# A change to a kernel

A Trainium2 kernel in raw Bass. Each change is traced through the code before it is run; then its result is given, and at the end why.

## The inputs

From the reference program:

~~~python
kernel_name = 'mk_prb_d1_jaxref_r4_49d362'
~~~

The reference program's inputs, by name, type and shape:

~~~text
L0_attn_x: float32 [4, 512, 512]
L0_attn_Win: float32 [2048, 512]
L0_attn_Wconv: float32 [1024, 1, 4]
L0_attn_bconv: float32 [1024]
L0_attn_Wx: float32 [160, 1024]
L0_attn_Wdt: float32 [1024, 128]
L0_attn_bdt: float32 [1024]
L0_attn_Wout: float32 [512, 1024]
L0_attn_A_log: float32 [1024, 16]
L0_attn_D: float32 [1024]
L0_ffn_w_gating: float32 [2, 512, 2048]
L0_ffn_w_linear: float32 [2048, 512]
~~~

## The kernel

This version passes the check below. Parts that the changes do not touch are left out, as marked.

~~~python
from contextlib import ExitStack
# ... lines 2 to 7 stand in the diff
ALU = mybir.AluOpType
ACT = mybir.ActivationFunctionType
P = 128
B, L, H = 4, 512, 512
DI, N, TAPS, R = 1024, 16, 4, 128
HID = 2048
T = B * L
HT = H // P
LT = L // P
KU = DI // P
EPS = 1e-5
FP8_MAX = 240.0
Z_CAP = 30.0
C_TAP, C_BCONV, C_BDT, C_D, NCOL = 0, 4, 5, 6, 7
CHUNK = 2048
CHUNKS = (2 * H // P * HID + HID // P * H) // CHUNK
# ... lines 24 to 30 stand in the diff
FFN_UNITS, MOST = len(HIDS), max(HIDS)
GATE = {4: 8, 5: 0, 6: 8, 7: 4}
OUT_A = {4: 12, 5: 10, 6: 0, 7: 0}
OUT_A_ADDED = {(5, 6): 0, (6, 5): 1, (6, 9): 2, (7, 9): 3}
LIN = {4: (), 5: ((0, 6),), 6: ((1, 4), (2, 12)), 7: ((3, 8),)}
# ... lines 36 to 38 left out
def build(nc, x, xT, win_hs, win_gate, wdt, wx, cols, alog, wffn, wout, outT):
    dram = [nc.dram_tensor(name, shape, dt, kind="Internal").ap() for name, shape, dt in (
        ("xnT_d", [B, P, HT * L], F32), ("xn8_d", [B, P, HT * L], U8), ("unit_d", [B * KU, P, 3 * L], F32),
        ("bc_d", [B, 2 * N, L], F32), ("w8_d", [CHUNKS, P, CHUNK], U8))]
# ... lines 43 to 51 stand in the diff
            return ctx.enter_context(nc.sbuf_tensor(name, shape, dt))
        def ps(name, shape):
# ... lines 54 to 79 stand in the diff
        bc_ps = ps("bc_ps", [P, L])
        z_bank = [ps("z_ps", [P, L]), dt_ps, bc_ps]
        ident_zero, ident_ready = sem("ident_zero"), sem("ident_ready")
        const_loaded, alog_loaded, neg_a_ready = sem("const_loaded"), sem("alog_loaded"), sem("neg_a_ready")
        x_loaded, x_rest_loaded = sem("x_loaded"), sem("x_rest_loaded")
# ... lines 85 to 158 stand in the diff
            links = [0]
            def link(ins, base=0):
                links[0] += 1
                ins.then_inc(dve_done, 1)
# ... lines 163 to 169 stand in the diff
                link(ins)
                var, dev, r, step = (a[:, first:last] for a in (vare, sd, rstd, newton))
                nc.vector.tensor_scalar(var, moments[:, first:last, 1], EPS, None, ALU.add).then_inc(var_ready, 1)
                dve.wait_ge(sd_ready, n)
                link(nc.vector.reciprocal(r, dev))
                link(nc.vector.tensor_tensor(step, r, r, ALU.mult))
# ... lines 176 to 200 stand in the diff
                    for back in range(1, TAPS):
                        ins = nc.vector.scalar_tensor_tensor(
                            out=conv[:, k % 2, back:L], in0=proj[k % 3][:, 0:L - back],
                            scalar=cols_sb[:, k, C_TAP + TAPS - 1 - back:C_TAP + TAPS - back],
                            in1=conv[:, k % 2, back:L], op0=ALU.mult, op1=ALU.add)
# ... lines 206 to 221 stand in the diff
                    if k >= 3:
                        dve.wait_ge(dt_ready, b * KU + k - 2 + KU)
                    nc.vector.tensor_scalar(soft[:, k % 3, :], z_bank[k % 3][:, :], cols_sb[:, k, C_BDT:C_BDT + 1], Z_CAP,
                                            ALU.add, ALU.min).then_inc(z_ready, 1)
                capped(0)
# ... lines 227 to 238 stand in the diff
                for h in range(first, last):
# ... lines 240 to 260 stand in the diff
                        act.wait_ge(hs_ready, b * KU + k - 1)
                    nc.scalar.activation(conv[:, k % 2, :], proj[k % 3][:, :], ACT.Identity,
                                         bias=cols_sb[:, k, C_BCONV:C_BCONV + 1],
                                         scale=cols_sb[:, k, C_TAP + TAPS - 1:C_TAP + TAPS]).then_inc(tap_ready, 1)
                def silu(k):
                    act.wait_ge(conv_ready, b * KU + k + 1)
                    act.wait_ge(du_ready, b * KU + k + 1)
# ... lines 268 to 273 stand in the diff
                    nc.scalar.activation(hsd[:, k % 2, :], hs[:, k, :], ACT.Copy,
                                         scale=cols_sb[:, k, C_D:C_D + 1]).then_inc(hsd_ready, 1)
# ... lines 276 to 299 stand in the diff
                for h in range(first, last):
                    if h == 0:
                        pe.wait_ge(xn_ready, b + 1)
                    pe.wait_ge(xnT_ready, b * HT + h + 1)
# ... lines 304 to 349 stand in the diff
        for c in range(4):
            pieces[1 + after + c].append((name, h, c))
    if k < FFN_UNITS:
        for i in range(2 * HIDS[k]):
# ... lines 354 to 360 left out
        for h, after in LIN[k]:
# ... lines 362 to 364 left out
def bank_plan():
# ... lines 366 to 369 left out
                order.append((k, "back", 0))
            order += [(k, name, h) for name, h, c in pieces if c == 0]
    plan = {}
    for n, group in enumerate(order):
# ... lines 374 to 380 stand in the diff
        def sb(name, shape, dt=F32):
            return ctx.enter_context(nc.sbuf_tensor(name, shape, dt))
        def ps(name, shape):
# ... lines 384 to 391 stand in the diff
        xn8 = sb("xn8_b", [P, HT, L], U8)
        wout_sb = sb("wout_sb", [P, KU, H])
        wlin = sb("wlin", [P, HID // P, H], U8)
        wffn = sb("wffn", [P, 2, MOST, HT, 2, P], U8)
        y2 = sb("y2", [P, KU, L])
        sg = sb("sg", [P, 2, L])
        dbu = sb("dbu", [P, SLOTS, L])
        early = sb("early", [P, EARLY, L])
        prod = sb("prod", [P, PRODS, L])
        gate_bf = sb("gate_bf", [P, MOST, L], BF16)
        up_bf = sb("up_bf", [P, MOST, L], BF16)
        act8 = sb("act8", [P, HID // P, L], U8)
        ffn_bf = sb("ffn_bf", [P, L], BF16)
        acc = sb("acc", [P, HT, L])
        y_t = sb("y_t", [P, L])
        da = [ps(f"da{i}", [P, L]) for i in range(SLOTS)]
# ... lines 408 to 414 stand in the diff
        wffn_loaded = [sem(f"wffn_loaded{i}") for i in range(2)]
        xnT_loaded, xn8_loaded = sem("xnT_loaded"), sem("xn8_loaded")
        acc_loaded = [sem(f"acc_loaded{h}") for h in range(HT)]
        out_stored = [sem(f"out_stored{h}") for h in range(HT)]
        da_ready, dbu_ready, scanned = sem("da_ready"), sem("dbu_ready"), sem("scanned")
        prod_ready, prod_used = sem("prod_ready"), sem("prod_used")
        y_t_ready, back_mm, y2_ready = sem("y_t_ready"), sem("back_mm"), sem("y2_ready")
        gate_mm, sg_ready = sem("gate_mm"), sem("sg_ready")
        ffn_mm, ffn_copied, gelu_ready = sem("ffn_mm"), sem("ffn_copied"), sem("gelu_ready")
        act_bf_ready, act8_ready = sem("act_bf_ready"), sem("act8_ready")
        lin_mm, lin_copied, lin_added = sem("lin_mm"), sem("lin_copied"), sem("lin_added")
        out_a_mm, out_a_added = sem("out_a_mm"), sem("out_a_added")
        out_b_mm, out_b_added = sem("out_b_mm"), sem("out_b_added")
        waited = sem("waited_b")
        block = ctx.enter_context(nc.Block())
# ... lines 430 to 433 left out
        def bank_read(b, k, name, at):
            if name == "ffn":
                return ffn_copied, ffn_groups(b, k) + at + 1
# ... lines 437 to 442 left out
            return {"lin": lin_copied, "out_a": out_a_added}[name], b * HT + at + 1
        def unit_loads(b, k):
            return b * (16 * KU // 2) + 16 * (k // 2) + 16
        def run_units(eng, body):
            for k in range(HT):
                body(0, k, True)
            with eng.Fori(0, B - 1) as b:
                for k in range(HT, KU):
                    body(b, k, False)
                for k in range(HT):
                    body(b + 1, k, False)
            for k in range(HT, KU):
                body(B - 1, k, False)
        def row(tensor, n):
            return tensor[bass.ds(n, 1), :, :].rearrange("o p n -> p (o n)")
        @block.sync
        def _(sp):
            def wait(semaphore, value):
                sp.wait_ge(semaphore, value)
                sp.sem_inc(waited, 1)
            def load_unit(u, slot):
                sp.dma_start(unit[:, slot, :, :].rearrange("p w l -> p (w l)"), row(unit_d, u)).then_inc(unit_loaded[slot], 16)
            def load_wgate(k):
# ... lines 466 to 472 stand in the diff
                    tile = sum(HIDS[:k]) + j
                    sp.dma_start(wffn[:, k % 2, j, :, :, :].rearrange("p h s c -> p (h s c)"),
                                 w8_d[tile // 2, :, tile % 2 * (CHUNK // 2):(tile % 2 + 1) * (CHUNK // 2)]).then_inc(wffn_loaded[k % 2], 16)
            def load_xnT(b):
                sp.dma_start(xnT[:, :, :].rearrange("p k l -> p (k l)"), row(xnT_d, b)).then_inc(xnT_loaded, 16)
            def load_xn8(b):
                sp.dma_start(xn8[:, :, :].rearrange("p k l -> p (k l)"), row(xn8_d, b)).then_inc(xn8_loaded, 16)
            def load_acc(b, h):
                sp.dma_start(acc[:, h, :], xT[h * P:(h + 1) * P, bass.ds(b * L, L)]).then_inc(acc_loaded[h], 16)
            def store_out(b, h):
# ... lines 483 to 494 stand in the diff
                    load_xnT(0)
            load_unit(1, 1)
            load_wgate(1)
            load_wffn(1)
            sp.dma_start(wlin[:, :, :].rearrange("p (c k) h -> p c (k h)", c=4),
                         w8_d[HID // P // 2:CHUNKS, :, :].rearrange("c p n -> p c n")).then_inc(const_loaded, 16)
            sp.dma_start(wout_sb[:, :, :], wout).then_inc(const_loaded, 16)
            for h in range(HT):
                load_acc(0, h)
            def loads(b, k, opening):
                u = b * KU + k
                last_batch = isinstance(b, int) and not opening
                if not (opening and k == 0) and not (last_batch and k == KU - 1):
                    wait(da_ready, u * N)
                    wait(dbu_ready, u * N)
                    wait(prod_used, u * N - N + 1 + PRODS)
                    load_unit(u + 1, (k + 1) % 2)
                    wait(gate_mm, u)
                    load_wgate((k + 1) % KU)
                if k < FFN_UNITS - 1 and not (opening and k == 0):
                    wait(ffn_mm, ffn_groups(b, k))
# ... lines 516 to 550 left out
        def _(act):
# ... lines 552 to 554 left out
            def body(b, k, opening):
# ... lines 556 to 558 left out
                for n in range(N):
                    if n == EARLY and not first:
                        act.wait_ge(gate_mm, u)
                        nc.scalar.activation(sg[:, before % 2, :], mm[plan[(before, "gate", 0)][0]][:, :], ACT.Silu).then_inc(sg_ready, 1)
                        if before < FFN_UNITS:
                            act.wait_ge(ffn_copied, ffn_groups(b, k))
                            tiles = gate_bf[:, 0:HIDS[before], :]
# ... lines 566 to 576 left out
                    if k < FFN_UNITS and 0 <= n - 6 < 2 * HIDS[k]:
# ... lines 578 to 581 left out
                        nc.scalar.activation((gate_bf, up_bf)[s][:, j, :], mm[plan[(k, "ffn", n - 6)][0]][:, :],
                                             ACT.Copy).then_inc(ffn_copied, 1)
                    if (k, n) in LIN_COPIED:
# ... lines 585 to 587 left out
                        nc.scalar.activation(ffn_bf[:, :], mm[plan[(LIN_MADE[h], "lin", h)][0]][:, :], ACT.Copy).then_inc(lin_copied, 1)
            nc.scalar.preload_act_table_set("natural_log_exp_and_others")
            run_units(act, body)
            act.wait_ge(gate_mm, B * KU)
            nc.scalar.activation(sg[:, (KU - 1) % 2, :], mm[plan[(KU - 1, "gate", 0)][0]][:, :], ACT.Silu).then_inc(sg_ready, 1)
            sum_of(B * KU - 1)
        @block.gpsimd
        def _(pool):
# ... lines 596 to 599 left out
            def body(b, k, opening):
                u = b * KU + k
                for n in range(N):
                    if n == 0:
                        pool.wait_ge(unit_loaded[k % 2], unit_loads(b, k))
                    if k == 0 and n % NS == 0:
# ... lines 606 to 612 stand in the diff
                        add_lin(b - 1, HT - 1)
            pool.sem_inc(lin_added, 1)
            run_units(pool, body)
            add_lin(B - 1, HT - 1)
        @block.vector
        def _(dve):
            def times_c(b, k, n):
                u = b * KU + k
                dve.wait_ge(scanned, u * N + n + 1)
# ... lines 622 to 628 stand in the diff
                nc.vector.tensor_tensor(y2[:, k, :], bank[:, :], sg[:, k % 2, :], ALU.mult).then_inc(y2_ready, 1)
            def add_first_half(b, h):
                dve.wait_ge(acc_loaded[h], b * 16 + 16)
                dve.wait_ge(out_a_mm, b * HT + h + 1)
                nc.vector.tensor_tensor(acc[:, h, :], mm[plan[(HT + h, "out_a", h)][0]][:, :], acc[:, h, :],
                                        ALU.add).then_inc(out_a_added, 1)
            def add_second_half(b, h, bank):
                dve.wait_ge(out_b_mm, b * HT + h + 1)
                dve.wait_ge(lin_added, b * HT + h + 2)
                nc.vector.tensor_tensor(acc[:, h, :], bank[:, :], acc[:, h, :], ALU.add).then_inc(out_b_added, 1)
            def body(b, k, opening):
                u = b * KU + k
                first = opening and k == 0
                for n in range(N):
                    dve.wait_ge(da_ready, u * N + n + 1)
                    dve.wait_ge(dbu_ready, u * N + n + 1)
                    if n < EARLY and not (first and n < SLOTS):
                        dve.wait_ge(prod_ready, u * N - SLOTS + n + 1)
                    nc.vector.tensor_tensor_scan(da[n % SLOTS][:, :], da[n % SLOTS][:, :] if n >= EARLY else early[:, n, :], dbu[:, n % SLOTS, :], 0.0,
                                                 ALU.mult, ALU.add).then_inc(scanned, 1)
                    if n > 0:
                        times_c(b, k, n - 1)
                    elif k > 0:
                        times_c(b, k - 1, N - 1)
                    elif not opening:
                        times_c(b - 1, KU - 1, N - 1)
                    if n == 3 and 1 <= k < HT and not opening:
                        add_second_half(b - 1, k - 1, mm[plan[(k - 1, "out_b", k - 1)][0]])
                    if n == 4 and 1 <= k <= FFN_UNITS:
                        tiles = gate_bf[:, 0:HIDS[k - 1], :]
                        dve.wait_ge(gelu_ready, b * FFN_UNITS + k)
                        nc.vector.tensor_tensor(tiles, tiles, up_bf[:, 0:HIDS[k - 1], :], ALU.mult).then_inc(act_bf_ready, 1)
                    if n == 5 and 1 <= k <= FFN_UNITS:
                        dve.wait_ge(act_bf_ready, b * FFN_UNITS + k)
                        dve.sem_inc(waited, 1)
                        nc.vector.tensor_scalar(act8[:, sum(HIDS[:k - 1]):sum(HIDS[:k]), :].bitcast(FP8), gate_bf[:, 0:HIDS[k - 1], :],
                                                FP8_MAX, -FP8_MAX, ALU.min, ALU.max, saturate=False).then_inc(act8_ready, 1)
                    if n == 6 and not first:
                        gated(u - 1, (k - 1) % KU, mm[plan[(k, "back", 0)][0]])
                    if (k, n) in OUT_A_ADDED:
                        add_first_half(b, OUT_A_ADDED[k, n])
                    if n == N - 1 and k == HT - 1 and not opening:
                        add_second_half(b - 1, k, mm[plan[(k, "out_b", k)][0]])
# ... lines 672 to 677 left out
        def _(pe):
            def back(u, bank):
                pe.wait_ge(y_t_ready, u + 1)
                for t in range(LT):
                    ins = nc.tensor.transpose(bank[:, t * P:(t + 1) * P], y_t[:, t * P:(t + 1) * P], ident[:, :])
# ... lines 683 to 686 left out
            def take_bank(b, k, group, opening):
                bank, befores = plan[(k,) + group]
# ... lines 689 to 695 left out
            def beside(b, k, piece, opening):
# ... lines 697 to 699 left out
                if name == "ffn":
# ... lines 701 to 705 left out
                    bank = take_bank(b, k, (name, h), opening)
                    pe.sem_inc(waited, 1)
                    for f in range(HT):
                        ins = nc.tensor.matmul(bank[:, :], wffn[:, k % 2, j, f, s, :].bitcast(FP8), xn8[:, f, :].bitcast(FP8),
# ... lines 710 to 714 left out
                bank = group_bank[name]
                if name == "gate":
# ... lines 717 to 720 left out
                    ins = nc.tensor.matmul(bank[:, :], wgate[:, k % 2, c * P:(c + 1) * P], xnT[:, c, :],
                                           start=(c == 0), stop=(c == 3))
                    done = gate_mm
                elif name == "lin":
# ... lines 725 to 728 left out
                    for i in range(4 * c, 4 * c + 4):
                        ins = nc.tensor.matmul(bank[:, :], wlin[:, i, h * P:(h + 1) * P].bitcast(FP8), act8[:, i, :].bitcast(FP8),
                                               start=(i == 0), stop=(i == HID // P - 1))
                    done = lin_mm
                elif name == "out_a":
# ... lines 734 to 736 left out
                    ins = project_out(bank, h, c, 0)
                    done = out_a_mm
                else:
                    if c == 0:
                        pe.wait_ge(y2_ready, b * KU)
                    ins = project_out(bank, h, KU // 2 + c, KU // 2)
# ... lines 743 to 745 left out
            def body(b, k, opening):
                u = b * KU + k
                first = opening and k == 0
                before, *after = pe_pieces(k)
                for piece in before:
                    beside(b, k, piece, opening)
                pe.wait_ge(unit_loaded[k % 2], unit_loads(b, k))
                if not first:
                    pe.wait_ge(y_t_ready, u)
                for t in range(LT):
                    nc.tensor.matmul(yT[:, t * P:(t + 1) * P], unit[:, k % 2, 2, t * P:(t + 1) * P], ident[:, :],
                                     start=(t == 0), stop=False, is_transpose=True, skip_group_check=True)
                if not first:
                    back(u - 1, take_bank(b, k, ("back", 0), opening))
                for n, pieces in enumerate(after):
                    pe.wait_ge(prod_ready, u * N + n + 1)
                    for t in range(LT):
                        ins = nc.tensor.matmul(yT[:, t * P:(t + 1) * P], prod[:, n % PRODS, t * P:(t + 1) * P], ident[:, :],
                                               start=False, stop=(n == N - 1), is_transpose=True, skip_group_check=True)
                    ins.then_inc(prod_used, 1)
                    for piece in pieces:
                        beside(b, k, piece, opening)
# ... lines 768 to 775 left out
            for h in range(HT):
# ... lines 777 to 780 left out
                for c in range(KU // 2, KU):
                    ins = project_out(mm[(h + 1) % 3], h, c, KU // 2)
                ins.then_inc(out_b_mm, 1)
def kernel(L0_attn_x, L0_attn_Win, L0_attn_Wconv, L0_attn_bconv, L0_attn_Wx, L0_attn_Wdt, L0_attn_bdt,
# ... lines 785 to 790 left out
    win_hs = win[0].transpose(3, 0, 2, 1).reshape(P, KU, HT * P)
    win_gate = win[1].transpose(0, 3, 2, 1).reshape(KU, P, HT * P)
    wdt = np.asarray(L0_attn_Wdt).T
    wx = np.asarray(L0_attn_Wx).reshape(R + 2 * N, KU, P).transpose(2, 1, 0)
    columns = [np.asarray(L0_attn_Wconv).reshape(DI, TAPS)]
    columns += [np.asarray(a).reshape(DI, 1) for a in (L0_attn_bconv, L0_attn_bdt, L0_attn_D)]
    cols = np.concatenate(columns, 1).reshape(KU, P, NCOL).transpose(1, 0, 2)
    alog = np.asarray(L0_attn_A_log).reshape(KU, P, N).transpose(1, 0, 2)
# ... lines 799 to 802 left out
    wout = np.asarray(L0_attn_Wout).reshape(H, KU, P).transpose(2, 1, 0)
# ... lines 804 to 810 left out
    outT = nc.dram_tensor("out", (H, T), F32, kind="ExternalOutput").ap()
# ... lines 812 to 814 left out
~~~

## The check

Each version is built for the chip and then run in the instruction-level simulator with its race detector on. The run must end, and the outputs must be finite and agree with the reference within bounds. A version can fail by a data race, a semaphore race, a deadlock, NaN or inf, wrong values, a read of memory that it has not written, or a refusal by the build. The simulator fills memory that was never written with NaN and refuses most reads of bytes that still belong to an earlier tile.

## Change 1, to the kernel above

~~~diff
--- before.py
+++ after.py
@@ -2,6 +2,7 @@
 import concourse.bass as bass
 from concourse import mybir
 F32 = mybir.dt.float32
+F32R = mybir.dt.float32r
 BF16 = mybir.dt.bfloat16
 FP8 = mybir.dt.float8e4
 U8 = mybir.dt.uint8
@@ -24,7 +25,9 @@
 CHUNKS_PER_B = CHUNKS // B
 NS = 2
 G = N // NS
+G_AHEAD = 6
 SLOTS = 4
+DTS = 4
 EARLY = 5
 PRODS = 8
 HIDS = (3, 3, 3, 3, 4)
@@ -43,9 +46,11 @@
     with ExitStack() as both:
         ident = both.enter_context(nc.sbuf_tensor("ident", [P, P], F32))
         neg_a = both.enter_context(nc.sbuf_tensor("neg_a", [P, KU, N], F32))
-        block_a(nc, x, win_hs, wx, wdt, cols, alog, wffn, ident, neg_a, dram)
-        block_b(nc, xT, win_gate, wout, outT, ident, neg_a, dram)
-def block_a(nc, x, win_hs, wx, wdt, cols, alog, wffn, ident, neg_a, dram):
+        b_all = [both.enter_context(nc.sbuf_tensor(f"b_all{g}", [P, NS, L], F32)) for g in range(G_AHEAD)]
+        b_loaded = [both.enter_context(nc.semaphore(f"b_loaded{g}")) for g in range(G)]
+        block_a(nc, x, win_hs, wx, wdt, cols, alog, wffn, ident, neg_a, b_all, b_loaded, dram)
+        block_b(nc, xT, win_gate, wout, outT, ident, neg_a, b_all, b_loaded, dram)
+def block_a(nc, x, win_hs, wx, wdt, cols, alog, wffn, ident, neg_a, b_all, b_loaded, dram):
     xnT_d, xn8_d, unit_d, bc_d, w8_d = dram
     with ExitStack() as ctx:
         def sb(name, shape, dt=F32):
@@ -54,26 +59,34 @@
             return ctx.enter_context(nc.psum_tensor(name, shape, F32))
         def sem(name):
             return ctx.enter_context(nc.semaphore(name))
-        x_all = sb("x_all", [P, B * LT, H])
+        x_rest = sb("x_rest", [P, (B - 1) * LT, H])
         stats = sb("stats", [P, B * LT, 6])
         moments = sb("moments", [P, B * LT, 2])
         vare, sd, rstd, newton = (sb(n, [P, B * LT]) for n in ("vare", "sd", "rstd", "newton"))
         xn = sb("xn", [P, LT, H])
         xnT = sb("xnT", [P, HT, L])
-        xn8 = sb("xn8", [P, HT * L], U8)
+        xnT_hi = sb("xnT_hi", [P, HT, L], F32R)
+        xnT_lo = sb("xnT_lo", [P, HT, L], F32R)
+        xn8 = sb("xn8", [P, HT, L], U8)
         cols_sb = sb("cols_sb", [P, KU, NCOL])
-        win_sb = sb("win_sb", [P, KU, HT * P])
+        win_sb = sb("win_sb", [P, 2, HT * P])
+        win_hi = sb("win_hi", [P, KU, HT * P], F32R)
+        win_lo = sb("win_lo", [P, KU, HT * P], F32R)
         wx_sb = sb("wx_sb", [P, KU, R + 2 * N])
+        wx_hi = sb("wx_hi", [P, KU, R + 2 * N], F32R)
+        wx_lo = sb("wx_lo", [P, KU, R + 2 * N], F32R)
         wdt_sb = sb("wdt_sb", [P, DI])
         conv = sb("conv", [P, 2, L])
         hs = sb("hs", [P, KU, L])
+        hs_hi = sb("hs_hi", [P, 2, L], F32R)
+        hs_lo = sb("hs_lo", [P, 2, L], F32R)
         hsd = sb("hsd", [P, 2, L])
         dtin = sb("dtin", [P, L])
         bc = sb("bc", [2 * N, L])
         soft = sb("soft", [P, 3, L])
-        dt_du = sb("dt_du", [P, 2, 2, L])
-        wf = sb("wf", [P, CHUNKS_PER_B, CHUNK])
-        w8 = sb("w8", [P, CHUNKS_PER_B, CHUNK], U8)
+        dt_du = sb("dt_du", [P, DTS, 2, L])
+        wf = sb("wf", [P, CHUNK])
+        w8 = sb("w8", [P, CHUNK], U8)
         tp = [ps(f"tp{i}", [P, L]) for i in range(2)]
         proj = [ps(f"proj{i}", [P, L]) for i in range(3)]
         dt_ps = ps("dt_ps", [P, L])
@@ -85,74 +98,108 @@
         var_ready, sd_ready = sem("var_ready"), sem("sd_ready")
         xn_ready, xn_used = sem("xn_ready"), sem("xn_used")
         tp_ready, xnT_ready, xnT_stored = sem("tp_ready"), sem("xnT_ready"), sem("xnT_stored")
-        xn8_ready, xn8_stored = sem("xn8_ready"), sem("xn8_stored")
-        wf_loaded = [sem(f"wf_loaded{i}") for i in range(CHUNKS_PER_B)]
-        w8_ready = sem("w8_ready")
-        w8_stored = [sem(f"w8_stored{i}") for i in range(CHUNKS_PER_B)]
+        xn8_stored = sem("xn8_stored")
+        wf_loaded, w8_ready, w8_stored = sem("wf_loaded"), sem("w8_ready"), sem("w8_stored")
+        win_loaded, win_split = [sem(f"win_loaded{i}") for i in range(2)], sem("win_split")
+        win_hi_ready, wx_hi_ready, wx_split = sem("win_hi_ready"), sem("wx_hi_ready"), sem("wx_split")
+        lo_ready = sem("lo_ready")
+        hs_hi_ready, hs_lo_ready, ssm_summed = sem("hs_hi_ready"), sem("hs_lo_ready"), sem("ssm_summed")
         proj_ready, tap_ready, conv_ready, hs_ready = sem("proj_ready"), sem("tap_ready"), sem("conv_ready"), sem("hs_ready")
         hsd_ready, hsd_stored = sem("hsd_ready"), [sem(f"hsd_stored{i}") for i in range(2)]
-        ssm_ready, ssm_copied, bc_stored = sem("ssm_ready"), sem("ssm_copied"), sem("bc_stored")
+        ssm_copied, bc_stored = sem("ssm_copied"), sem("bc_stored")
         dt_mm, z_ready, exp_done, soft_ready = sem("dt_mm"), sem("z_ready"), sem("exp_done"), sem("soft_ready")
         dt_ready, du_ready = sem("dt_ready"), sem("du_ready")
-        dt_du_stored = [sem(f"dt_du_stored{i}") for i in range(2)]
+        dt_du_stored = [sem(f"dt_du_stored{i}") for i in range(DTS)]
         dve_done = sem("dve_done")
         waited = sem("waited")
         block = ctx.enter_context(nc.Block())
         def row(tensor, n):
             return tensor[bass.ds(n, 1), :, :].rearrange("o p n -> p (o n)")
+        def run_batches(eng, body):
+            with eng.Fori(0, B - 1) as b:
+                body(b, False)
+            body(B - 1, True)
         @block.sync
         def _(sp):
             def wait(semaphore, value):
                 sp.wait_ge(semaphore, value)
                 sp.sem_inc(waited, 1)
-            for b in range(B):
-                sp.dma_start(x_all[:, b * LT:(b + 1) * LT, :], x[b * L:(b + 1) * L, :].rearrange("(t p) h -> p t h", p=P)
+            def load_x(b):
+                tiles = x_rest[:, (b - 1) * LT:b * LT, :] if b else xn[:, :, :]
+                sp.dma_start(tiles, x[b * L:(b + 1) * L, :].rearrange("(t p) h -> p t h", p=P)
                              ).then_inc(x_rest_loaded if b else x_loaded, 16)
-                if b == 0:
-                    sp.dma_start(win_sb[:, :, :], win_hs).then_inc(const_loaded, 16)
+            def load_chunk(c):
+                sp.dma_start(wf[:, :], row(wffn, c)).then_inc(wf_loaded, 16)
+            load_x(0)
+            for k in range(KU):
+                if k == 2:
                     sp.dma_start(cols_sb[:, :, :], cols).then_inc(const_loaded, 16)
                     sp.dma_start(wx_sb[:, :, :], wx).then_inc(const_loaded, 16)
                     sp.dma_start(wdt_sb[:, :], wdt).then_inc(const_loaded, 16)
-            sp.dma_start(neg_a[:, :, :], alog).then_inc(alog_loaded, 16)
-            with sp.Fori(0, B) as b:
-                for i in range(CHUNKS_PER_B):
-                    wait(w8_ready, b * CHUNKS_PER_B + i + 1)
-                    sp.dma_start(wf[:, i, :], row(wffn, b * CHUNKS_PER_B + i)).then_inc(wf_loaded[i], 16)
+                    sp.dma_start(neg_a[:, :, :], alog).then_inc(alog_loaded, 16)
+                if k >= 2:
+                    sp.wait_ge(win_split, k - 1)
+                sp.dma_start(win_sb[:, k % 2, :], win_hs[:, k, :]).then_inc(win_loaded[k % 2], 16)
+            for b in range(1, B):
+                load_x(b)
+            load_chunk(0)
+            def body(b, last):
+                def chunk(i):
+                    c = b * CHUNKS_PER_B + i
+                    wait(w8_ready, c + 1)
+                    sp.dma_start(row(w8_d, c), w8[:, :]).then_inc(w8_stored, 16)
+                    if not (last and i == CHUNKS_PER_B - 1):
+                        load_chunk(c + 1)
                 wait(xnT_ready, b * HT + HT + 2)
                 sp.dma_start(row(xnT_d, b), xnT[:, :, :].rearrange("p k l -> p (k l)")).then_inc(xnT_stored, 16)
-                wait(xn8_ready, b + 2)
-                sp.dma_start(row(xn8_d, b), xn8[:, :]).then_inc(xn8_stored, 16)
-                for i in range(CHUNKS_PER_B):
-                    wait(w8_ready, b * CHUNKS_PER_B + i + 1 + CHUNKS_PER_B)
-                    sp.dma_start(row(w8_d, b * CHUNKS_PER_B + i), w8[:, i, :]).then_inc(w8_stored[i], 16)
+                sp.dma_start(row(xn8_d, b), xn8[:, :, :].rearrange("p k l -> p (k l)")).then_inc(xn8_stored, 16)
+                if last:
+                    sp.wait_ge(bc_stored, 32)
+                    for g in range(len(b_all)):
+                        sp.dma_start(b_all[g][:, :, :].rearrange("p n l -> p (n l)"),
+                                     bc_d[0:1, g * NS:(g + 1) * NS, :].rearrange("o n l -> o (n l)").broadcast_to([P, NS * L])
+                                     ).then_inc(b_loaded[g], 16)
                 for k in range(KU):
                     wait(hsd_ready, b * KU + k + 2)
                     sp.dma_start(row(unit_d, b * KU + k)[:, 2 * L:3 * L], hsd[:, k % 2, :]).then_inc(hsd_stored[k % 2], 16)
+                    if k in (1, 4):
+                        chunk(k // 3)
                 wait(ssm_copied, b + 1)
                 sp.dma_start(row(bc_d, b), bc[:, :]).then_inc(bc_stored, 16)
+                chunk(2)
                 for k in range(KU):
                     wait(du_ready, b * KU + k + 1 + KU)
-                    sp.dma_start(row(unit_d, b * KU + k)[:, 0:2 * L], dt_du[:, k % 2, :, :].rearrange("p w l -> p (w l)")
-                                 ).then_inc(dt_du_stored[k % 2], 16)
-            for stored in [xnT_stored, xn8_stored, bc_stored] + w8_stored:
+                    sp.dma_start(row(unit_d, b * KU + k)[:, 0:2 * L], dt_du[:, k % DTS, :, :].rearrange("p w l -> p (w l)")
+                                 ).then_inc(dt_du_stored[k % DTS], 16)
+            run_batches(sp, body)
+            for stored in (xnT_stored, xn8_stored, bc_stored):
                 wait(stored, 16 * B + 16)
-            for stored in hsd_stored + dt_du_stored:
+            wait(w8_stored, 16 * CHUNKS + 16)
+            for stored in hsd_stored:
                 wait(stored, 16 * B * (KU // 2) + 16)
+            for stored in dt_du_stored:
+                wait(stored, 16 * B * (KU // DTS) + 16)
         @block.gpsimd
         def _(pool):
             nc.gpsimd.memset(ident[:, :], 0.0).then_inc(ident_zero, 1)
             pool.wait_ge(ident_zero, 1)
             nc.gpsimd.affine_select(out=ident[:, :], in_=ident[:, :], compare_op=ALU.not_equal, fill=1.0,
                                     base=0, pattern=[[-1, P]], channel_multiplier=1).then_inc(ident_ready, 1)
-            with pool.Fori(0, B) as b:
-                pool.wait_ge(xnT_ready, b * HT + HT + 2)
-                pool.wait_ge(xn8_stored, b * 16 + 16)
-                pool.sem_inc(waited, 1)
-                nc.gpsimd.tensor_copy(xn8[:, :].bitcast(FP8), xnT[:, :, :].rearrange("p k l -> p (k l)"),
-                                      saturate=False).then_inc(xn8_ready, 1)
+            for k in range(KU):
+                pool.wait_ge(win_hi_ready, k + 1)
+                nc.gpsimd.tensor_tensor(win_lo[:, k, :], win_sb[:, k % 2, :], win_hi[:, k, :], ALU.subtract).then_inc(win_split, 1)
+                if k == 2:
+                    pool.wait_ge(wx_hi_ready, 1)
+                    nc.gpsimd.tensor_tensor(wx_lo[:, :, :], wx_sb[:, :, :], wx_hi[:, :, :], ALU.subtract).then_inc(wx_split, 1)
+            def body(b, last):
+                for k in range(KU):
+                    pool.wait_ge(hs_hi_ready, b * KU + k + 1)
+                    pool.wait_ge(ssm_summed, b * KU + k + 1)
+                    nc.gpsimd.tensor_tensor(hs_lo[:, k % 2, :], hs[:, k, :], hs_hi[:, k % 2, :], ALU.subtract).then_inc(hs_lo_ready, 1)
                 for k in range(KU):
                     pool.wait_ge(dt_ready, b * KU + k + 1 + KU)
-                    nc.gpsimd.tensor_tensor(dt_du[:, k % 2, 1, :], dt_du[:, k % 2, 0, :], hs[:, k, :], ALU.mult).then_inc(du_ready, 1)
+                    nc.gpsimd.tensor_tensor(dt_du[:, k % DTS, 1, :], dt_du[:, k % DTS, 0, :], hs[:, k, :], ALU.mult).then_inc(du_ready, 1)
+            run_batches(pool, body)
         @block.vector
         def _(dve):
             STATS_LINKS, CONV_LINKS = 6, 2
@@ -163,7 +210,7 @@
                 dve.wait_ge(dve_done, base + links[0])
             def layernorm(first, last, n):
                 for t in range(first, last):
-                    ins = nc.vector.bn_stats(out=stats[:, t, :], in_=x_all[:, t, :])
+                    ins = nc.vector.bn_stats(out=stats[:, t, :], in_=xn[:, t, :] if t < LT else x_rest[:, t - LT, :])
                 link(ins)
                 for t in range(first, last):
                     ins = nc.vector.bn_aggr(out=moments[:, t, :], in_=stats[:, t, :])
@@ -176,25 +223,28 @@
                 link(nc.vector.tensor_tensor(step, step, var, ALU.mult))
                 link(nc.vector.tensor_scalar(step, step, -0.5, 1.5, ALU.mult, ALU.add))
                 link(nc.vector.tensor_tensor(r, r, step, ALU.mult))
-            def normalise(b):
+            def normalise(b, x_tile):
                 for t in range(LT):
-                    tile = bass.ds(b * LT + t, 1)
-                    ins = nc.vector.tensor_scalar(xn[:, t, :], x_all[:, tile, :].rearrange("p o h -> p (o h)"),
-                                                  moments[:, tile, 0:1].rearrange("p o c -> p (o c)"), rstd[:, tile],
-                                                  ALU.subtract, ALU.mult)
+                    at = bass.ds(b * LT + t, 1)
+                    ins = nc.vector.tensor_scalar(xn[:, t, :], x_tile(t), moments[:, at, 0:1].rearrange("p o c -> p (o c)"),
+                                                  rstd[:, at], ALU.subtract, ALU.mult)
                 ins.then_inc(xn_ready, 1)
-            dve.sem_inc(w8_ready, CHUNKS_PER_B)
+            def low_tiles(b):
+                for h in range(HT):
+                    dve.wait_ge(xnT_ready, b * HT + h + 1 + 2)
+                    nc.vector.tensor_tensor(xnT_lo[:, h, :], xnT[:, h, :], xnT_hi[:, h, :], ALU.subtract).then_inc(lo_ready, 1)
             dve.sem_inc(dt_ready, KU)
             dve.wait_ge(x_loaded, 16)
             layernorm(0, LT, 1)
-            normalise(0)
+            normalise(0, lambda t: xn[:, t, :])
+            low_tiles(0)
             dve.wait_ge(x_rest_loaded, 16 * (B - 1))
             layernorm(LT, B * LT, 2)
             dve.wait_ge(neg_a_ready, 1)
             nc.vector.tensor_scalar(neg_a[:, :, :], neg_a[:, :, :], -1.0, None, ALU.mult).then_inc(neg_a_ready, 1)
-            dve.wait_ge(const_loaded, 64)
+            dve.wait_ge(const_loaded, 48)
             before = links[0]
-            with dve.Fori(0, B) as b:
+            def body(b, last):
                 links[0] = before
                 for k in range(KU):
                     dve.wait_ge(tap_ready, b * KU + k + 1)
@@ -206,16 +256,18 @@
                         if back < TAPS - 1:
                             link(ins, b * (KU * CONV_LINKS))
                     ins.then_inc(conv_ready, 1)
-                    if k == 1:
+                    if k == 0 and not last:
                         dve.wait_ge(xn_used, b + 1)
-                        normalise((b + 1) % B)
-                    if 2 <= k < 2 + CHUNKS_PER_B:
-                        i = k - 2
-                        dve.wait_ge(wf_loaded[i], b * 16 + 16)
-                        dve.wait_ge(w8_stored[i], b * 16 + 16)
+                        normalise(b + 1, lambda t: x_rest[:, bass.ds(b * LT + t, 1), :].rearrange("p o h -> p (o h)"))
+                    if k in (1, 4, 7):
+                        c = b * CHUNKS_PER_B + k // 3
+                        dve.wait_ge(wf_loaded, c * 16 + 16)
+                        dve.wait_ge(w8_stored, c * 16 + 16)
                         dve.sem_inc(waited, 1)
-                        nc.vector.tensor_scalar(w8[:, i, :].bitcast(FP8), wf[:, i, :], FP8_MAX, -FP8_MAX,
+                        nc.vector.tensor_scalar(w8[:, :].bitcast(FP8), wf[:, :], FP8_MAX, -FP8_MAX,
                                                 ALU.min, ALU.max, saturate=False).then_inc(w8_ready, 1)
+                if not last:
+                    low_tiles(b + 1)
                 assert links[0] == before + KU * CONV_LINKS
                 def capped(k):
                     dve.wait_ge(dt_mm, b * KU + k + 1)
@@ -227,12 +279,13 @@
                 capped(1)
                 for k in range(KU):
                     dve.wait_ge(soft_ready, b * KU + k + 1)
-                    dve.wait_ge(dt_du_stored[k % 2], b * (16 * KU // 2) + 16 * (k // 2) + 16)
+                    dve.wait_ge(dt_du_stored[k % DTS], b * (16 * KU // DTS) + 16 * (k // DTS) + 16)
                     nc.vector.scalar_tensor_tensor(
-                        out=dt_du[:, k % 2, 0, :], in0=z_bank[k % 3][:, :], scalar=cols_sb[:, k, C_BDT:C_BDT + 1],
+                        out=dt_du[:, k % DTS, 0, :], in0=z_bank[k % 3][:, :], scalar=cols_sb[:, k, C_BDT:C_BDT + 1],
                         in1=soft[:, k % 3, :], op0=ALU.add, op1=ALU.max).then_inc(dt_ready, 1)
                     if k + 2 < KU:
                         capped(k + 2)
+            run_batches(dve, body)
         @block.scalar
         def _(act):
             def copy_tiles(b, first, last):
@@ -240,21 +293,32 @@
                     act.wait_ge(tp_ready, b * HT + h + 1)
                     if h == 0:
                         act.wait_ge(xnT_stored, b * 16 + 16)
-                        act.wait_ge(xn8_ready, b + 1)
+                        act.wait_ge(xn8_stored, b * 16 + 16)
+                    nc.scalar.activation(xnT_hi[:, h, :], tp[h % 2][:, :], ACT.Copy)
+                    nc.scalar.activation(xn8[:, h, :].bitcast(FP8), tp[h % 2][:, :], ACT.Copy, saturate=False)
                     nc.scalar.activation(xnT[:, h, :], tp[h % 2][:, :], ACT.Copy).then_inc(xnT_ready, 1)
             act.sem_inc(xnT_ready, 2)
-            act.sem_inc(xn8_ready, 1)
+            act.sem_inc(ssm_summed, 2)
             act.sem_inc(du_ready, KU)
             act.sem_inc(hsd_ready, 1)
             act.wait_ge(var_ready, 1)
             nc.scalar.activation(sd[:, 0:LT], vare[:, 0:LT], ACT.Sqrt).then_inc(sd_ready, 1)
+            def split_win(k):
+                act.wait_ge(win_loaded[k % 2], 16 * (k // 2) + 16)
+                nc.scalar.activation(win_hi[:, k, :], win_sb[:, k % 2, :], ACT.Copy).then_inc(win_hi_ready, 1)
+            split_win(0)
+            split_win(1)
             copy_tiles(0, 0, HT)
+            for k in range(2, KU):
+                split_win(k)
+                if k == 2:
+                    act.wait_ge(const_loaded, 48)
+                    nc.scalar.activation(wx_hi[:, :, :], wx_sb[:, :, :], ACT.Copy).then_inc(wx_hi_ready, 1)
             act.wait_ge(var_ready, 2)
             nc.scalar.activation(sd[:, LT:], vare[:, LT:], ACT.Sqrt).then_inc(sd_ready, 1)
             act.wait_ge(alog_loaded, 16)
             nc.scalar.activation(neg_a[:, :, :], neg_a[:, :, :], ACT.Exp).then_inc(neg_a_ready, 1)
-            act.wait_ge(const_loaded, 64)
-            with act.Fori(0, B) as b:
+            def body(b, last):
                 def newest_tap(k):
                     act.wait_ge(proj_ready, b * KU + k + 1)
                     if k >= 2:
@@ -268,6 +332,10 @@
                     if k == 0:
                         act.wait_ge(hsd_ready, b * KU + 1)
                     nc.scalar.activation(hs[:, k, :], conv[:, k % 2, :], ACT.Silu).then_inc(hs_ready, 1)
+                def high_part(k):
+                    act.wait_ge(hs_ready, b * KU + k + 1)
+                    act.wait_ge(ssm_summed, b * KU + k + 1)
+                    nc.scalar.activation(hs_hi[:, k % 2, :], hs[:, k, :], ACT.Copy).then_inc(hs_hi_ready, 1)
                 def skip_term(k):
                     act.wait_ge(hs_ready, b * KU + k + 1)
                     act.wait_ge(hsd_stored[k % 2], b * (16 * KU // 2) + 16 * (k // 2) + 16)
@@ -276,24 +344,27 @@
                 newest_tap(0)
                 for k in range(1, KU):
                     newest_tap(k)
+                    silu(k - 1)
                     if k >= 2:
                         skip_term(k - 2)
-                    silu(k - 1)
-                copy_tiles(b + 1, 0, 2)
+                    high_part(k - 1)
+                silu(KU - 1)
                 skip_term(KU - 2)
-                silu(KU - 1)
-                copy_tiles(b + 1, 2, HT)
+                high_part(KU - 1)
+                if not last:
+                    copy_tiles(b + 1, 0, HT)
                 skip_term(KU - 1)
-                act.wait_ge(ssm_ready, b + 1)
+                nc.scalar.preload_act_table_set("natural_log_exp_and_others")
+                act.wait_ge(ssm_summed, b * KU + KU + 2)
                 act.wait_ge(bc_stored, b * 16 + 16)
                 nc.scalar.activation(dtin[:, :], dt_ps[:, :], ACT.Copy)
                 nc.scalar.activation(bc[:, :], bc_ps[0:2 * N, :], ACT.Copy).then_inc(ssm_copied, 1)
-                nc.scalar.preload_act_table_set("natural_log_exp_and_others")
                 for k in range(KU):
                     act.wait_ge(z_ready, b * KU + k + 1)
                     nc.scalar.activation(soft[:, k % 3, :], soft[:, k % 3, :], ACT.Exp).then_inc(exp_done, 1)
                     act.wait_ge(exp_done, b * KU + k + 1)
                     nc.scalar.activation(soft[:, k % 3, :], soft[:, k % 3, :], ACT.Ln, bias=1.0).then_inc(soft_ready, 1)
+            run_batches(act, body)
         @block.tensor
         def _(pe):
             def transposes(b, first, last):
@@ -304,46 +375,61 @@
                     for t in range(LT):
                         ins = nc.tensor.transpose(tp[h % 2][:, t * P:(t + 1) * P], xn[:, t, h * P:(h + 1) * P], ident[:, :])
                     ins.then_inc(tp_ready, 1)
-            for stored in [xnT_stored, xn8_stored, bc_stored] + w8_stored + hsd_stored + dt_du_stored:
+            def products(bank, hi, lo, high, low, start, stop):
+                nc.tensor.matmul(bank, hi, low, start=start, stop=False)
+                nc.tensor.matmul(bank, lo, high, start=False, stop=False)
+                return nc.tensor.matmul(bank, hi, high, start=False, stop=stop)
+            def project(b, k):
+                if k >= 3:
+                    pe.wait_ge(conv_ready, b * KU + k - 2)
+                if k == 0:
+                    pe.wait_ge(xnT_ready, b * HT + HT + 2)
+                    pe.wait_ge(lo_ready, b * HT + HT)
+                pe.wait_ge(win_split, k + 1)
+                for h in range(HT):
+                    part = slice(h * P, (h + 1) * P)
+                    ins = products(proj[k % 3][:, :], win_hi[:, k, part], win_lo[:, k, part], xnT_hi[:, h, :], xnT_lo[:, h, :],
+                                   h == 0, h == HT - 1)
+                    if k == 0 and h == 0:
+                        ins.then_inc(xn_used, 1)
+                ins.then_inc(proj_ready, 1)
+            for stored in [xnT_stored, xn8_stored, bc_stored, w8_stored] + hsd_stored + dt_du_stored:
                 pe.sem_inc(stored, 16)
             pe.wait_ge(ident_ready, 1)
             transposes(0, 0, HT)
-            pe.wait_ge(const_loaded, 64)
-            with pe.Fori(0, B) as b:
-                def project(k):
-                    if k >= 3:
-                        pe.wait_ge(conv_ready, b * KU + k - 2)
-                    for h in range(HT):
-                        ins = nc.tensor.matmul(proj[k % 3][:, :], win_sb[:, k, h * P:(h + 1) * P], xnT[:, h, :],
-                                               start=(h == 0), stop=(h == HT - 1))
-                        if k == 0 and h == 0:
-                            ins.then_inc(xn_used, 1)
-                    ins.then_inc(proj_ready, 1)
+            project(0, 0)
+            project(0, 1)
+            pe.wait_ge(const_loaded, 48)
+            pe.wait_ge(wx_split, 1)
+            def body(b, last):
                 def ssm_inputs(k):
-                    pe.wait_ge(hs_ready, b * KU + k + 1)
+                    pe.wait_ge(hs_lo_ready, b * KU + k + 1)
                     if k == 0:
                         pe.wait_ge(dt_ready, b * KU + KU)
-                    nc.tensor.matmul(dt_ps[:, :], wx_sb[:, k, 0:R], hs[:, k, :], start=(k == 0), stop=(k == KU - 1))
-                    ins = nc.tensor.matmul(bc_ps[0:2 * N, :], wx_sb[:, k, R:R + 2 * N], hs[:, k, :],
-                                           start=(k == 0), stop=(k == KU - 1))
-                    if k == KU - 1:
-                        ins.then_inc(ssm_ready, 1)
-                pe.wait_ge(xnT_ready, b * HT + HT + 2)
-                project(0)
-                project(1)
-                for k in range(2, KU):
-                    project(k)
-                    ssm_inputs(k - 2)
-                transposes(b + 1, 0, 2)
-                ssm_inputs(KU - 2)
-                transposes(b + 1, 2, HT)
-                ssm_inputs(KU - 1)
-                pe.wait_ge(ssm_copied, b + 1)
-                for k in range(KU):
+                    high, low = hs_hi[:, k % 2, :], hs_lo[:, k % 2, :]
+                    products(dt_ps[:, :], wx_hi[:, k, 0:R], wx_lo[:, k, 0:R], high, low, k == 0, k == KU - 1)
+                    products(bc_ps[0:2 * N, :], wx_hi[:, k, R:], wx_lo[:, k, R:], high, low, k == 0, k == KU - 1
+                             ).then_inc(ssm_summed, 1)
+                def project_dt(k):
                     if k >= 3:
                         pe.wait_ge(dt_ready, b * KU + k - 2 + KU)
                     nc.tensor.matmul(z_bank[k % 3][:, :], wdt_sb[:, k * P:(k + 1) * P], dtin[:, :],
                                      start=True, stop=True).then_inc(dt_mm, 1)
+                for k in range(2, KU):
+                    project(b, k)
+                    if k >= 3:
+                        ssm_inputs(k - 3)
+                ssm_inputs(KU - 3)
+                if not last:
+                    transposes(b + 1, 0, HT)
+                ssm_inputs(KU - 2)
+                ssm_inputs(KU - 1)
+                pe.wait_ge(ssm_copied, b + 1)
+                for k in range(KU):
+                    project_dt(k)
+                    if k in (2, 5) and not last:
+                        project(b + 1, k // 3)
+            run_batches(pe, body)
 def pe_pieces(k):
     pieces = [[] for _ in range(1 + N)]
     def group(after, name, h=0):
@@ -374,7 +460,7 @@
         twice = [(g, True, i) for i, g in enumerate(order)] + [(g, False, i) for i, g in enumerate(order[:n])]
         plan[group] = (n % 3, [(g, wrapped) for g, wrapped, i in reversed(twice) if i % 3 == n % 3][:3])
     return plan
-def block_b(nc, xT, win_gate, wout, outT, ident, neg_a, dram):
+def block_b(nc, xT, win_gate, wout, outT, ident, neg_a, b_all, b_loaded, dram):
     xnT_d, xn8_d, unit_d, bc_d, w8_d = dram
     plan = bank_plan()
     with ExitStack() as ctx:
@@ -384,8 +470,8 @@
             return ctx.enter_context(nc.psum_tensor(name, shape, F32))
         def sem(name):
             return ctx.enter_context(nc.semaphore(name))
-        b_all = sb("b_all", [P, N, L])
-        c_all = sb("c_all", [P, N, L])
+        b_all = b_all + [sb(f"b_all{g}", [P, NS, L]) for g in range(G_AHEAD, G)]
+        c_all = [sb(f"c_all{g}", [P, NS, L]) for g in range(G)]
         unit = sb("unit", [P, 2, 3, L])
         wgate = sb("wgate", [P, 2, HT * P])
         xnT = sb("xnT_b", [P, HT, L])
@@ -408,7 +494,6 @@
         yT = ps("yT", [P, L])
         mm = [ps(f"mm{i}", [P, L]) for i in range(3)]
         const_loaded = sem("const_loaded_b")
-        b_loaded = [sem(f"b_loaded{g}") for g in range(G)]
         c_loaded = [sem(f"c_loaded{g}") for g in range(G)]
         unit_loaded = [sem(f"unit_loaded{i}") for i in range(2)]
         wgate_loaded = [sem(f"wgate_loaded{i}") for i in range(2)]
@@ -466,7 +551,7 @@
                 sp.dma_start(wgate[:, k % 2, :], win_gate[k]).then_inc(wgate_loaded[k % 2], 16)
             def load_states(b, g, all_, first, loaded):
                 src = bc_d[bass.ds(b, 1), first + g * NS:first + (g + 1) * NS, :].rearrange("o n l -> o (n l)")
-                sp.dma_start(all_[:, g * NS:(g + 1) * NS, :].rearrange("p n l -> p (n l)"),
+                sp.dma_start(all_[g][:, :, :].rearrange("p n l -> p (n l)"),
                              src.broadcast_to([P, NS * L])).then_inc(loaded[g], 16)
             def load_wffn(k):
                 for j in range(HIDS[k]):
@@ -483,12 +568,12 @@
                 wait(out_b_added, b * HT + h + 1 + HT)
                 sp.dma_start(outT[h * P:(h + 1) * P, bass.ds(b * L, L)], acc[:, h, :]).then_inc(out_stored[h], 16)
             load_unit(0, 0)
-            load_states(0, 0, b_all, 0, b_loaded)
             load_states(0, 0, c_all, N, c_loaded)
             load_xn8(0)
             load_wffn(0)
             for g in range(1, G):
-                load_states(0, g, b_all, 0, b_loaded)
+                if g >= G_AHEAD:
+                    load_states(0, g, b_all, 0, b_loaded)
                 load_states(0, g, c_all, N, c_loaded)
                 if g == 4:
                     load_wgate(0)
@@ -606,7 +691,7 @@
                         pool.wait_ge(b_loaded[n // NS], b * 16 + 16)
                     if not (opening and k == 0 and n < SLOTS):
                         pool.wait_ge(scanned, u * N + n - SLOTS + 1)
-                    nc.gpsimd.tensor_tensor(dbu[:, n % SLOTS, :], unit[:, k % 2, 1, :], b_all[:, n, :], ALU.mult).then_inc(dbu_ready, 1)
+                    nc.gpsimd.tensor_tensor(dbu[:, n % SLOTS, :], unit[:, k % 2, 1, :], b_all[n // NS][:, n % NS, :], ALU.mult).then_inc(dbu_ready, 1)
                     if (k, n) in LIN_ADDED:
                         add_lin(b, LIN_ADDED[k, n])
                     if n == 9 and k == 0 and not opening:
@@ -622,7 +707,7 @@
                 dve.wait_ge(prod_used, u * N + n + 1)
                 if k == 0 and n % NS == 0:
                     dve.wait_ge(c_loaded[n // NS], b * 16 + 16)
-                nc.vector.tensor_tensor(prod[:, n % PRODS, :], da[n % SLOTS][:, :], c_all[:, n, :], ALU.mult).then_inc(prod_ready, 1)
+                nc.vector.tensor_tensor(prod[:, n % PRODS, :], da[n % SLOTS][:, :], c_all[n // NS][:, n % NS, :], ALU.mult).then_inc(prod_ready, 1)
             def gated(u, k, bank):
                 dve.wait_ge(back_mm, u + 1)
                 dve.wait_ge(sg_ready, u + 1)
~~~

### Trace

1. Hunks in order.
- Constants `F32R`, `G_AHEAD = 6`, `DTS = 4`.
- `build`: six `b_all` tiles and eight `b_loaded` semaphores span both blocks.
- Block A buffers: `x_rest`, hi/lo pairs for `xnT`, `win`, `wx`, `hs`; `win_sb` 2 slots; `dt_du` 4 slots; single `wf`, `w8`.
- New semaphores; `run_batches` runs b = 0..2 in a loop, then b = 3.
- SP: batch 0 into `xn`, staged `win` loads, chunk chain, early `b_all` loads.
- Pool: low parts of `win`, `wx`, `hs`.
- DVE: in-place `normalise(0)`, `low_tiles`, casts at k = 1, 4, 7.
- ACT: high parts, `xn8`, reordered body.
- PE: three-matmul `products`; `project(b + 1, 0/1)` pulled forward.
- Block B: `b_all`, `c_all` become lists.

2. SBUF in block A, bytes per partition, running sum. `ident`, `neg_a` 1024; `b_all` 6×4096 → 25600; `x_rest` 24576 → 50176; statistics 768 → 50944; `xn`, `xnT`, hi, lo 32768 → 83712; `xn8` 2048 → 85760; `cols_sb` 224 → 85984; `win_sb` 4096 → 90080; `win_hi/lo` 32768 → 122848; three `wx` 15360 → 138208; `wdt_sb`, `conv` 8192 → 146400; `hs` 16384 → 162784; `hs_hi`, `hs_lo`, `hsd` 12288 → 175072; `dtin`, `bc` 4096 → 179168; `soft` 6144 → 185312; `dt_du` 16384 → 201696; `wf` 8192, `w8` 2048 → 211936. The Trainium skill, "SBUF — State Buffer", gives about 208 KiB usable. The margin is about 900 bytes, and every size is a multiple of 32. Block B still holds 8×4096 for each of `b_all` and `c_all`. PSUM stays at 2+3+3 = 8 banks.

3. Prologue. Can load k overwrite `win_sb[:, k % 2]` too early? `sp.wait_ge(win_split, k - 1)` means Pool finished k−2, and Pool waited `win_hi_ready` k−1, so ACT's read is also over. One DMA is in flight per `win_loaded`; the waits are 16, 16, 32 … 64. `const_loaded` gets three DMAs, matching 48. Pool at k = 2 needs `wx_hi_ready`, which ACT gives after `split_win(2)`; those loads are issued before SP's first wait. `x_rest` follows `win_split` 6, and ACT waits `var_ready` 2 only after all splits. No cycle forms.

4. `xn`. `bn_stats` reads batch 0 under `x_loaded`; the `link` waits precede the in-place normalise. `normalise(b + 1)` reads `x_rest[b*4 + t]`: rows 0..3 at b = 0, 8..11 at b = 2, within 12. It waits `xn_used` b+1, raised inside `project(b, 0)`, a matmul behind the transposes of batch b. The Trainium skill, "PSUM — Partial Sum Buffer", states that matmuls complete in program order and that the ScalarE queue is strict FIFO.

5. `xnT`, hi, lo, `xn8`. The two new ACT copies carry no increment; the third copy raises `xnT_ready` behind them on that FIFO. `low_tiles(b)` waits b·4+h+3, which is the preset 2 plus copy h. `project(b, 0)` waits `lo_ready` b·4+4. Can batch b+1 overwrite these while they are read? `copy_tiles` waits `tp_ready`, raised by transposes after `project(b, 7)`, which itself follows `lo_ready`. The removed `xn8_ready` wait is replaced by `xn8_stored` (b+1)·16+16, the store of batch b. Layer-normed values stay below √512 ≈ 23, inside FP8 range.

6. Chunks. CHUNKS = (16384+8192)/2048 = 12, 3 per batch. DVE casts c = 3b + 0, 1, 2 at k = 1, 4, 7, waiting `wf_loaded` and `w8_stored` at 16c+16. SP waits `w8_ready` c+1, stores c and loads c+1; the load of c = 12 is skipped. Is there a cycle? The cast at k = 4 needs `chunk(0)`, after `skip_term(1)` in ACT trip 3, which needs only conv 2. The cast at k = 7 needs `skip_term(4)` in trip 6, which needs conv 5. `chunk(2)` follows `ssm_copied` and feeds the next batch. The final wait 16·12+16 = 208 equals the preset plus twelve stores.

7. `hs_hi`, `hs_lo`. With u = 8b+k and preset 2, `ssm_summed >= u + 1` means units 0..u−2 are summed, and u−2 was the last user of slot k%2. For u = 0, 1 only the preset can satisfy it, since PE needs `hs_lo_ready` first. Pool's read of `hs_hi` for u−2 precedes that sum through `hs_lo_ready`. Cycle test: `high_part(k - 1)` needs sum k−3, issued right after `project(b, k)`. `high_part(7)` needs sum 5, issued before the transposes; transpose h = 2 needs copy h = 0, which ACT issues next. The last wait, 8·3+10 = 34, equals 2+32. `silu(k)` of the next batch waits `du_ready`, which descends from `dt_mm`, `ssm_copied` and all sums, so the new readers of `hs` are finished.

8. Early projections. `k // 3` gives 0 at k = 2 and 1 at k = 5. `project(b + 1, 0)` writes `proj[0]` with no `conv_ready` wait; could DVE still read it for unit 6? PE has passed `hs_lo_ready` 8b+8, which descends from `silu(7)` and `conv_ready` 8b+8. The same chain covers `proj[1]` and `proj[2]`. DVE issues `low_tiles(b + 1)` before `capped(0)`, so `lo_ready` does not depend on `dt_mm`. Each group sets `start` on its first matmul only, in its own bank.

9. `dt_du`. Each slot takes two stores per batch: waits 32b+16 and 32b+32; final 16·4·2+16 = 144. Pool's write of the second half follows `dt_ready`, hence the stored wait.

10. Early `b_all` loads. Can `bc_stored >= 32` be met by another mix? ACT waits 16 before `ssm_copied` 1, so the preset comes first; store 1 is issued only after ACT saw 32. The value 32 therefore means row 0 of `bc_d` has landed. The later store writes row 3. Block B waits `b_loaded[n // NS]` at 16 for b = 0; groups 0..5 get it in block A, groups 6, 7 in block B, once each. The reloads for later batches are left out.

11. Operand legality. Pool touches SBUF only. No DMA writes an `F32R` tile; ACT, DVE and Pool produce them. Both operands of each new matmul are `F32R`, with 512 columns into one bank, and the 32-column output starts at partition 0. On Pool writing `F32R` and ACT writing FP8 with `saturate=False`, the Trainium skill does not say. hi·lo + lo·hi + hi·hi drops only the lo·lo term. `Copy` is in every table set, so the moved preload does not affect the two copies behind it.

12. Weighing. All counts match, no cycle appeared, and space fits by about 900 bytes. The open points are that thin margin and the builder's handling of the new dtypes; neither is a shown fault. The riskiest new access is the unguarded-looking write of `proj[0]` by `project(b + 1, 0)`, closed by `pe.wait_ge(hs_lo_ready, b * KU + k + 1)` at k = 7. The version is expected to pass.

Verdict before the run: it passes the check (chance of passing: 70 in 100).

### Result

The version passed the check.

## Why change 1 passed

A near version failed with a data race:

~~~text
PsumBankConflict: PSUM bank conflict (core 0): DVE READ(tp0) and the earlier Activation READ(tp0) both use PSUM bank 0, partitions 0-31, and nothing orders them: the earlier instruction is Activation instruction #6 and engine DVE is only synchronized with Activation instructions through #4.
Prior Instruction I-1020 : ACT Activation out=[dt.float32@xnT_set:[[2048, 128], [1, 512]]] in=[dt.float32@tp0_set:[[512, 128], [1, 512]], 0, 1, 0] func=ActivationFunctionType.Copy  update:S[xnT_ready]++1
[cut]
~~~

From that version to this one (the hunks that bear on the fault; 3 others are left out):

~~~diff
--- before.py
+++ after.py
@@ -232,6 +232,6 @@
             def low_tiles(b):
                 for h in range(HT):
-                    dve.wait_ge(hi_ready, b * HT + h + 1)
-                    nc.vector.tensor_tensor(xnT_lo[:, h, :], tp[h % 2][:, :], xnT_hi[:, h, :], ALU.subtract).then_inc(lo_ready, 1)
+                    dve.wait_ge(xnT_ready, b * HT + h + 1 + 2)
+                    nc.vector.tensor_tensor(xnT_lo[:, h, :], xnT[:, h, :], xnT_hi[:, h, :], ALU.subtract).then_inc(lo_ready, 1)
             dve.sem_inc(dt_ready, KU)
             dve.wait_ge(x_loaded, 16)
@@ -295,9 +295,8 @@
                         act.wait_ge(xnT_stored, b * 16 + 16)
                         act.wait_ge(xn8_stored, b * 16 + 16)
-                    nc.scalar.activation(xnT_hi[:, h, :], tp[h % 2][:, :], ACT.Copy).then_inc(hi_ready, 1)
+                    nc.scalar.activation(xnT_hi[:, h, :], tp[h % 2][:, :], ACT.Copy)
                     nc.scalar.activation(xn8[:, h, :].bitcast(FP8), tp[h % 2][:, :], ACT.Copy, saturate=False)
                     nc.scalar.activation(xnT[:, h, :], tp[h % 2][:, :], ACT.Copy).then_inc(xnT_ready, 1)
             act.sem_inc(xnT_ready, 2)
-            act.sem_inc(lo_ready, 2)
             act.sem_inc(ssm_summed, 2)
             act.sem_inc(du_ready, KU)
~~~

The most fragile spot is how `xnT_lo` is formed. The passing `low_tiles` reads `xnT[:, h, :]` from SBUF after `dve.wait_ge(xnT_ready, b * HT + h + 1 + 2)`. That count is the preset 2 plus the third ACT copy of tile h, which stands behind the `xnT_hi` copy on ACT's queue. DVE does not read `tp` at all, so after the transposes only ACT reads those banks.

The near version subtracted from `tp[h % 2][:, :]` directly, after `hi_ready`, which the first of three ACT copies raises. ACT still had two reads of the same bank to run, for `xn8` and `xnT`. The message names this: DVE READ(tp0) against Activation READ(tp0), bank 0, partitions 0-31. DVE is synchronized only through #4, while I-1020, the copy into `xnT` that raises `xnT_ready`, is #6, two instructions later.

The rule comes from the message, and the Trainium skill, "PSUM — Partial Sum Buffer", states the same: two engines on one bank and quadrant at once collide, read against read included, and colliding readers mostly get wrong data. The near version's harm on a chip follows from that page (not run).

The trace in hindsight. The forecast was right. Step 5 decided it: it counted the `low_tiles` wait as b·4+h+3, the third copy, and `lo_ready` as b·4+4. It did not remark that reading `xnT` from SBUF keeps DVE off the `tp` banks, and step 12 ranked `proj[0]` as riskier than this place. Step 2's 211936 bytes rested on the approximate 208 KiB limit; step 10 noted the left-out reloads of `b_all`. The pass settles, for the build and the simulator, the thin margin, Pool writing `F32R` and ACT writing FP8; on the chip these are not run.

To carry over. When a change adds a VectorE reader of data that ScalarE evacuates from PSUM in several copies, check whether it reads the bank or the SBUF copy. If it reads the bank, it must be ordered against every ScalarE read of that bank and quadrant, the last one included, since two readers on one bank and quadrant also collide.
